# A change to a kernel

A Trainium2 kernel in Tile for eight cores. Each change is traced through the code before it is run; then its result is given, and at the end why.

## The inputs

From the reference program:

~~~python
kernel_name = 'mk_seq_preln_d1_jaxref_r8_6cd500'
~~~

The reference program's inputs, by name, type and shape, before any split over the cores:

~~~text
L0_attn_x: bfloat16 [4, 512, 256]
L0_attn_Wq: bfloat16 [256, 256]
L0_attn_Wk: bfloat16 [256, 256]
L0_attn_Wv: bfloat16 [256, 256]
L0_attn_Wo: bfloat16 [256, 256]
L0_attn_lq1: bfloat16 [8]
L0_attn_lk1: bfloat16 [8]
L0_attn_lq2: bfloat16 [8]
L0_attn_lk2: bfloat16 [8]
L0_ffn_router_weight: bfloat16 [16, 256]
L0_ffn_e_bias: bfloat16 [16]
L0_ffn_w_up: bfloat16 [16, 256, 128]
L0_ffn_w_down: bfloat16 [16, 128, 256]
L0_ffn_shared_up: bfloat16 [256, 512]
L0_ffn_shared_down: bfloat16 [512, 256]
~~~

## The kernel

This version passes the check below.

~~~python
import math
import numpy as np
import concourse.bass as bass
import concourse.tile as tile
from concourse import mybir
from concourse.libnrt import PhysicalAddress, get_dma_mask_from_physical, logical_to_physical_core_id
BF = mybir.dt.bfloat16
F32 = mybir.dt.float32
I16 = mybir.dt.int16
ALU = mybir.AluOpType
AF = mybir.ActivationFunctionType
AX = mybir.AxisListType
LAMBDA_INIT = 0.8 - 0.6 * math.exp(-0.3 * 12)
EPS = 1e-5
N_WARM = 8
PE_, ACT_, DVE_ = mybir.EngineType.PE, mybir.EngineType.Activation, mybir.EngineType.DVE
def route(k, node, logical):
    first = logical - logical % 8
    phys = [logical_to_physical_core_id(first + r, node, trn_type="TRN2") for r in range(8)]
    masks = []
    for p in phys:
        free = get_dma_mask_from_physical(p, phys[0])
        masks.append(sum(1 << e for e in range(16) if free >> e & 1))
    rank = logical % 8
    assert phys[rank] == k % 128
    return rank, PhysicalAddress.from_phys(phys[0]), masks[rank], sum(m.bit_count() for m in masks)
def input_shard_spec():
    return {"L0_attn_x": (("core_a", "core_b"), None, None)}
def _mask_table():
    k = np.arange(128)[:, None]
    i = np.arange(64)[None, :]
    big = np.float32(3.3895e38)
    return np.stack([np.where(k <= 2 * i + h, big, np.float32(0)) for h in range(2)]).astype(np.float32)
def kernel(tc, ins, outs):
    nc = tc.nc
    out = outs[0]
    x = ins["L0_attn_x"]
    pid = nc.partition_id()
    h = pid % 2
    mask_dram = nc.inline_tensor(_mask_table(), name="mask_tab")
    hv = np.zeros((128, 8), np.float32)
    for p in range(128):
        hv[p, (p % 32) // 8] = 8 ** -0.5
        hv[p, 4 + p // 32] = 1.0
    hv_dram = nc.inline_tensor(hv, name="hv_tab")
    tie_dram = nc.inline_tensor((-np.arange(16, dtype=np.float32) * 2.0 ** -22)[None], name="tie_tab")
    from contextlib import ExitStack
    with ExitStack() as es:
        cst = es.enter_context(tc.sbuf_pool(name="cst", bufs=1))
        wk = es.enter_context(tc.sbuf_pool(name="wk", bufs=2))
        pp = es.enter_context(tc.sbuf_pool(name="pp", bufs=8))
        psc = es.enter_context(tc.psum_pool(name="psc", bufs=2))
        ppo = es.enter_context(tc.psum_pool(name="ppo", bufs=1))
        ppd = es.enter_context(tc.psum_pool(name="ppd", bufs=1))
        pms = es.enter_context(tc.psum_pool(name="pms", bufs=2))
        nc.scalar.preload_act_table_set("natural_log_exp_and_others")
        zt = cst.tile([128, 512], BF, name="zt")
        nc.vector.memset(zt[:], 0.0)
        pz_ = ppo.tile([128, 512], F32, name="po")
        for i in range(N_WARM):
            nc.tensor.matmul(pz_[:], lhsT=zt[:, 0:128], rhs=zt[:], start=True, stop=True)
        xt = cst.tile([128, 4, 256], BF, name="xt")
        xv = x[0].rearrange("(t p) d -> p t d", p=128)
        nc.sync.dma_start(out=xt[:, 0:2], in_=xv[:, 0:2])
        nc.scalar.dma_start(out=xt[:, 2:4], in_=xv[:, 2:4])
        def load_w(name, eng, rows, cols):
            t = cst.tile([128, rows // 128, cols], BF, name=name)
            eng.dma_start(out=t[:], in_=ins[name].rearrange("(k p) c -> p k c", p=128))
            return t
        wq = load_w("L0_attn_Wq", nc.sync, 256, 256)
        wkk = load_w("L0_attn_Wk", nc.scalar, 256, 256)
        hvt = cst.tile([128, 8], F32, name="hvt")
        nc.sync.dma_start(out=hvt[:], in_=hv_dram[:])
        wv = load_w("L0_attn_Wv", nc.sync, 256, 256)
        lv = cst.tile([128, 4, 8], BF, name="lv")
        for i, n in enumerate(("L0_attn_lq1", "L0_attn_lk1", "L0_attn_lq2", "L0_attn_lk2")):
            nc.sync.dma_start(out=lv[:, i], in_=ins[n][:].partition_broadcast(128))
        ident = cst.tile([128, 128], BF, name="ident")
        nc.gpsimd.memset(ident[:], 1.0)
        nc.gpsimd.affine_select(
            out=ident[:], in_=ident[:], pattern=[[-1, 128]], compare_op=ALU.is_equal,
            fill=0.0, base=0, channel_multiplier=1,
        )
        epst = cst.tile([128, 1], F32, name="epst")
        nc.vector.memset(epst[:], EPS)
        lnli = cst.tile([128, 1], F32, name="lnli")
        nc.vector.memset(lnli[:], math.log(1.0 - LAMBDA_INIT))
        mask = cst.tile([128, 64], BF, name="mask")
        nc.gpsimd.dma_start(out=mask[:], in_=mask_dram[bass.ds(h, 1)].rearrange("o k i -> (o k) i"))
        VA = cst.tile([128, 4, 16, 17], BF, name="VA")
        nc.gpsimd.memset(VA[:, :, :, 16:17], 1.0)
        PZ = []
        for i in range(2):
            pz = cst.tile([128, 16, 128], BF, name=f"PZ{i}")
            nc.gpsimd.memset(pz[:, :, 0:64], 0.0)
            PZ.append(pz)
        wup = cst.tile([128, 2, 20, 128], BF, name="wup")
        wupv = ins["L0_ffn_w_up"].rearrange("e (k p) i -> p k e i", p=128)
        wo = load_w("L0_attn_Wo", nc.sync, 256, 256)
        for k in range(2):
            nc.sync.dma_start(out=wup[:, k, 0:16], in_=wupv[:, k])
        rw = cst.tile([16, 256], BF, name="rw")
        nc.sync.dma_start(out=rw[:], in_=ins["L0_ffn_router_weight"][:, :])
        nc.sync.dma_start(
            out=wup[:, :, 16:20].rearrange("p k e i -> p k (e i)"),
            in_=ins["L0_ffn_shared_up"].rearrange("(k p) i -> p k i", p=128),
        )
        wdn = cst.tile([128, 20, 256], BF, name="wdn")
        nc.sync.dma_start(out=wdn[:, 0:16], in_=ins["L0_ffn_w_down"].rearrange("e i d -> i e d"))
        nc.sync.dma_start(
            out=wdn[:, 16:20], in_=ins["L0_ffn_shared_down"].rearrange("(e i) d -> i e d", i=128)
        )
        bias = cst.tile([128, 16], BF, name="bias")
        nc.sync.dma_start(out=bias[:], in_=ins["L0_ffn_e_bias"][:].partition_broadcast(128))
        tie = cst.tile([128, 16], F32, name="tie")
        nc.sync.dma_start(out=tie[:], in_=tie_dram[0].partition_broadcast(128))
        xq = cst.tile([128, 2, 256], BF, name="xq")
        xqv = x[0].rearrange("(u p hh) d -> u p hh d", u=2, hh=2)
        for u in range(2):
            nc.gpsimd.dma_start(out=xq[:, u], in_=xqv[u][:, bass.ds(h, 1)].rearrange("p o d -> p (o d)"))
        every = cst.tile([128, 2, 8, 256], BF, name="every")
        nc.sync.dma_start(
            out=every[:].rearrange("p u (a b) d -> p (u a) (b d)", b=2),
            in_=zt[:].unsqueeze(1).to_broadcast([128, 8, 512]),
        )
        xT = cst.tile([128, 2, 512], BF, name="xT")
        KT = cst.tile([128, 2, 512], BF, name="KT")
        KM = cst.tile([128, 2, 4, 512], BF, name="KM")
        nc.gpsimd.memset(KM[:, :, :, 256:512], 0.0)
        QM = cst.tile([128, 2, 4, 256], BF, name="QM")
        mv1 = cst.tile([128, 4, 2], F32, name="mv1")
        ln1 = cst.tile([128, 4], F32, name="ln1")
        rs1 = cst.tile([128, 4], F32, name="rs1")
        st1 = cst.tile([128, 4, 6], F32, name="st1")
        def p_stats(t):
            nc.vector.bn_stats(out=st1[:, t], in_=xt[:, t])
        def p_rstd(u):
            for t in (2 * u, 2 * u + 1):
                nc.vector.bn_aggr(out=mv1[:, t], in_=st1[:, t])
            s = slice(2 * u, 2 * u + 2)
            nc.scalar.activation(out=ln1[:, s], in_=mv1[:, s, 1], func=AF.Ln, bias=epst[:])
            nc.scalar.activation(out=rs1[:, s], in_=ln1[:, s], func=AF.Exp, scale=-0.5)
        def p_xT(u):
            xh = wk.tile([128, 2, 256], BF, name="xh")
            pt = pms.tile([128, 2, 256], BF, name="ms")
            for t in range(2):
                tt = 2 * u + t
                nc.vector.tensor_scalar(
                    out=xh[:, t], in0=xt[:, tt], scalar1=mv1[:, tt, 0:1], scalar2=rs1[:, tt : tt + 1],
                    op0=ALU.subtract, op1=ALU.mult,
                )
                for k in range(2):
                    nc.tensor.transpose(
                        pt[:, k, 128 * t : 128 * t + 128], xh[:, t, 128 * k : 128 * k + 128], ident[:]
                    )
            us = slice(256 * u, 256 * u + 256)
            nc.vector.tensor_copy(out=xT[:, :, us], in_=pt[:])
        xTd = xT[:].rearrange("p k (i hh) -> p k i hh", hh=2)
        def p_kq(u, c, pk, pq):
            us = slice(256 * u, 256 * u + 256)
            uq = slice(128 * u, 128 * u + 128)
            cs = slice(128 * c, 128 * c + 128)
            for k in range(2):
                nc.tensor.matmul(
                    pk, lhsT=wkk[:, k, cs], rhs=xT[:, k, us], start=(k == 0), stop=(k == 1),
                )
            for k in range(2):
                nc.tensor.matmul(
                    pq, lhsT=wq[:, k, cs], rhs=xTd[:, k, uq, bass.ds(h, 1)],
                    start=(k == 0), stop=(k == 1),
                )
        def p_q_masked(u, c, pq):
            nc.vector.tensor_tensor(
                out=QM[:, c, :, 128 * u : 128 * u + 128], in0=pq.unsqueeze(1).to_broadcast([128, 4, 128]),
                in1=hvt[:, 0:4].unsqueeze(2).to_broadcast([128, 4, 128]), op=ALU.mult,
            )
        def p_v(u, eng):
            pv = pms.tile([128, 2, 256], F32, name="ms")
            for t in range(2):
                for k in range(2):
                    nc.tensor.matmul(
                        pv[:, t], lhsT=xT[:, k, 256 * u + 128 * t : 256 * u + 128 * t + 128],
                        rhs=wv[:, k], start=(k == 0), stop=(k == 1),
                    )
            eng(out=VA[:, 2 * u : 2 * u + 2, :, 0:16], in_=pv[:].rearrange("p t (v e) -> p t v e", e=16))
        with tc.manual_schedule(engines={PE_, ACT_, DVE_}):
            p_stats(0)
            p_stats(1)
            p_rstd(0)
            p_stats(2)
            p_stats(3)
            p_xT(0)
            pk0 = pms.tile([128, 256], F32, name="ms")
            pq0 = ppd.tile([128, 128], F32, name="pd")
            p_kq(0, 0, pk0[:], pq0[:])
            for r in range(4):
                nc.scalar.activation(
                    out=KM[:, 0, r, 0:256], in_=pk0[:], func=AF.Copy, scale=hvt[:, 4 + r : 5 + r],
                )
            p_q_masked(0, 0, pq0[:])
            p_rstd(1)
            pk1 = pms.tile([128, 256], F32, name="ms")
            pq1 = ppo.tile([128, 128], F32, name="po")
            p_kq(0, 1, pk1[:], pq1[:])
            p_q_masked(0, 1, pq1[:])
            nc.vector.tensor_copy(out=KT[:, 1, 0:256], in_=pk1[:])
            p_v(0, nc.vector.tensor_copy)
            for r in range(4):
                nc.vector.tensor_scalar(
                    out=KM[:, 1, r, 0:256], in0=KT[:, 1, 0:256], scalar1=hvt[:, 4 + r : 5 + r], scalar2=None,
                    op0=ALU.mult,
                )
        def prep1():
            p_xT(1)
            pk = pms.tile([128, 2, 256], F32, name="ms")
            pq = ppd.tile([128, 2, 128], F32, name="pd")
            for c in range(2):
                p_kq(1, c, pk[:, c], pq[:, c])
            nc.vector.tensor_copy(out=KT[:, :, 256:512], in_=pk[:])
            for c in range(2):
                p_q_masked(1, c, pq[:, c])
            for r in range(4):
                rs_ = slice(32 * r, 32 * r + 32)
                nc.gpsimd.tensor_copy(out=KM[rs_, :, r, 256:512], in_=KT[rs_, :, 256:512])
            p_v(1, nc.vector.tensor_copy)
        nlam = cst.tile([128, 1], F32, name="nlam")
        wrT = cst.tile([128, 2, 16], BF, name="wrT")
        biast = cst.tile([128, 16], F32, name="biast")
        def small_consts():
            lp = cst.tile([128, 2, 8], F32, name="lp")
            lvv = lv[:].rearrange("p (a b) e -> p a b e", b=2)
            nc.gpsimd.tensor_tensor(out=lp[:], in0=lvv[:, :, 0], in1=lvv[:, :, 1], op=ALU.mult)
            ls = cst.tile([128, 2], F32, name="ls")
            nc.vector.tensor_reduce(out=ls[:], in_=lp[:], axis=AX.X, op=ALU.add)
            le = cst.tile([128, 2], F32, name="le")
            nc.scalar.activation(out=le[:], in_=ls[:], func=AF.Exp)
            nc.vector.scalar_tensor_tensor(
                out=nlam[:], in0=le[:, 1:2], scalar=-LAMBDA_INIT, in1=le[:, 0:1],
                op0=ALU.add, op1=ALU.subtract,
            )
            pr = pms.tile([128, 2, 16], BF, name="ms")
            for k in range(2):
                nc.tensor.transpose(pr[:, k], rw[:, 128 * k : 128 * k + 128], ident[0:16, 0:16])
            nc.vector.tensor_scalar(out=wrT[:], in0=pr[:], scalar1=-1.0, scalar2=None, op0=ALU.mult)
            nc.gpsimd.tensor_tensor(out=biast[:], in0=bias[:], in1=tie[:], op=ALU.add)
        rms_ss = cst.tile([128, 2, 16], F32, name="rms_ss")
        att = cst.tile([128, 2, 16, 16], F32, name="att")
        y = cst.tile([128, 2, 256], BF, name="y")
        def attention(u, c):
            def apply_mask(ap, n, pool):
                m = mask[:].unsqueeze(1).to_broadcast([128, n, 64])
                if not pool:
                    nc.vector.tensor_tensor(out=ap, in0=ap, in1=m, op=ALU.min)
                else:
                    i = ap.bitcast(I16)
                    nc.gpsimd.tensor_tensor(out=i, in0=i, in1=m.bitcast(I16), op=ALU.min)
            po = ppo.tile([128, 16, 17], F32, name="po")
            started = [False]
            def pv_mm(P, j, kb, hd):
                nc.tensor.matmul(
                    po[:, hd], lhsT=P[:, j], rhs=VA[:, kb, 8 * c + hd // 2],
                    start=not started[0], stop=True, skip_group_check=True,
                )
                started[0] = True
            def odd_unit(kb):
                ps = psc.tile([128, 4, 4, 64], F32, name="sc")
                for r in range(4):
                    nc.tensor.matmul(
                        ps[:, r], lhsT=KM[:, c, r, 128 * kb : 128 * kb + 128],
                        rhs=QM[:, c, :, 128 * u + 64 : 128 * u + 128],
                        start=True, stop=True,
                    )
                P = PZ[c]
                nc.scalar.activation(
                    out=P[:, :, 64:128], in_=ps[:].rearrange("p r v q -> p (r v) q"), func=AF.Exp,
                )
                apply_mask(P[:, :, 64:128], 16, True)
                for hd in range(16):
                    pv_mm(P, hd, kb, hd)
            def full_unit(kb, rp):
                ps = psc.tile([128, 2, 512], F32, name="sc")
                for rr in range(2):
                    nc.tensor.matmul(
                        ps[:, rr], lhsT=KM[:, c, 2 * rp + rr, 128 * kb : 128 * kb + 128],
                        rhs=QM[:, c, :, 128 * u : 128 * u + 128],
                        start=True, stop=True,
                    )
                P = pp.tile([128, 8, 128], BF, name="P")
                nc.scalar.activation(
                    out=P[:].rearrange("p a q -> p (a q)"),
                    in_=ps[:].rearrange("p a n -> p (a n)"), func=AF.Exp,
                )
                if kb == 2 * u:
                    apply_mask(P[:, :, 0:64], 8, u == 1)
                for j in range(8):
                    pv_mm(P, j, kb, 8 * rp + j)
            def norm(rp):
                hs = slice(8 * rp, 8 * rp + 8)
                rec = wk.tile([128, 8], F32, name="rec")
                nc.vector.reciprocal(out=rec[:], in_=po[:, hs, 16])
                on = wk.tile([128, 8, 16], F32, name="on")
                nc.vector.tensor_tensor(
                    out=on[:], in0=po[:, hs, 0:16],
                    in1=rec[:].unsqueeze(2).to_broadcast([128, 8, 16]), op=ALU.mult,
                )
                onv = on[:].rearrange("p (a s) e -> p a s e", s=2)
                vs = slice(8 * c + 4 * rp, 8 * c + 4 * rp + 4)
                av = att[:, u, vs]
                nc.vector.scalar_tensor_tensor(
                    out=av, in0=onv[:, :, 1], scalar=nlam[:, 0:1], in1=onv[:, :, 0],
                    op0=ALU.mult, op1=ALU.add,
                )
                sq = wk.tile([128, 4, 16], F32, name="sq")
                nc.vector.tensor_tensor(out=sq[:], in0=av, in1=av, op=ALU.mult)
                nc.vector.tensor_reduce(out=rms_ss[:, u, vs], in_=sq[:], axis=AX.X, op=ALU.add)
            if u == 0:
                full_unit(0, 0)
                full_unit(0, 1)
                odd_unit(1)
                return norm
            else:
                odd_unit(3)
                for kb in (2, 1, 0):
                    full_unit(kb, 0)
                    if kb == 0:
                        norm(0)
                    full_unit(kb, 1)
                norm(1)
        def att_scale(u):
            lnr = wk.tile([128, 16], F32, name="lnr")
            nc.scalar.activation(out=lnr[:], in_=rms_ss[:, u], func=AF.Ln, scale=1.0 / 16, bias=epst[:])
            rr_ = wk.tile([128, 16], F32, name="rr_")
            nc.scalar.activation(out=rr_[:], in_=lnr[:], func=AF.Exp, scale=-0.5, bias=lnli[:])
            an = wk.tile([128, 16, 16], BF, name="an")
            nc.vector.tensor_tensor(
                out=an[:], in0=att[:, u], in1=rr_[:].unsqueeze(2).to_broadcast([128, 16, 16]), op=ALU.mult
            )
            return an
        class St:
            pass
        def post_a(u):
            S = St()
            S.u = u
            S.tail = u == 1
            pool, tag = (psc, "sc") if S.tail else (pms, "ms")
            an = att_scale(u)
            anf = an[:].rearrange("p v e -> p (v e)")
            pa = pool.tile([128, 2, 128], BF, name=tag)
            for k in range(2):
                nc.tensor.transpose(pa[:, k], anf[:, 128 * k : 128 * k + 128], ident[:])
            aT = wk.tile([128, 2, 128], BF, name="aT")
            nc.vector.tensor_copy(out=aT[:], in_=pa[:])
            pw = pool.tile([128, 256], F32, name=tag)
            for k in range(2):
                nc.tensor.matmul(pw[:], lhsT=aT[:, k], rhs=wo[:, k], start=(k == 0), stop=(k == 1))
            x1 = S.x1 = wk.tile([128, 256], F32, name="x1")
            nc.vector.tensor_tensor(out=x1[:], in0=pw[:], in1=xq[:, u], op=ALU.add)
            st = wk.tile([128, 6], F32, name="st")
            mv = wk.tile([128, 2], F32, name="mv")
            nc.vector.bn_stats(out=st[:], in_=x1[:])
            nc.vector.bn_aggr(out=mv[:], in_=st[:])
            xh = wk.tile([128, 2, 256], BF, name="x2hl")
            nc.vector.tensor_scalar(out=xh[:, 0], in0=x1[:], scalar1=mv[:, 0:1], scalar2=None, op0=ALU.subtract)
            nc.vector.scalar_tensor_tensor(
                out=xh[:, 1], in0=x1[:], scalar=mv[:, 0:1], in1=xh[:, 0], op0=ALU.subtract, op1=ALU.subtract,
            )
            ln = wk.tile([128, 1], F32, name="ln")
            nc.scalar.activation(out=ln[:], in_=mv[:, 1:2], func=AF.Ln, bias=epst[:])
            rs = wk.tile([128, 1], F32, name="rs")
            nc.scalar.activation(out=rs[:], in_=ln[:], func=AF.Exp, scale=-0.5)
            rs2 = S.rs2 = wk.tile([128, 1], F32, name="rs2")
            nc.scalar.activation(out=rs2[:], in_=ln[:], func=AF.Exp, scale=-1.0)
            x2T = S.x2T = wk.tile([128, 2, 2, 128], BF, name="x2T")
            px = pool.tile([128, 2, 2, 128], BF, name=tag)
            for s in range(2):
                for k in range(2):
                    nc.tensor.transpose(px[:, s, k], xh[:, s, 128 * k : 128 * k + 128], ident[:])
                if S.tail and s == 0:
                    nc.scalar.copy(out=x2T[:, s], in_=px[:, s])
                else:
                    nc.vector.tensor_copy(out=x2T[:, s], in_=px[:, s])
            plg = pool.tile([128, 16], F32, name=tag)
            for i, (s, k) in enumerate(((0, 0), (0, 1), (1, 0), (1, 1))):
                nc.tensor.matmul(plg[:], lhsT=x2T[:, s, k], rhs=wrT[:, k], start=(i == 0), stop=(i == 3))
            ex = wk.tile([128, 16], F32, name="ex")
            nc.scalar.activation(out=ex[:], in_=plg[:], func=AF.Exp, scale=rs[:, 0:1])
            scr = wk.tile([128, 16], F32, name="scr")
            nc.vector.tensor_scalar(out=ex[:], in0=ex[:], scalar1=1.0, scalar2=None, op0=ALU.add)
            nc.vector.reciprocal(out=scr[:], in_=ex[:])
            s8 = wk.tile([128, 4, 2, 4], F32, name="s8")
            nc.vector.tensor_tensor(
                out=s8[:], in0=scr[:].rearrange("p (g o e) -> p g o e", g=4, o=1).to_broadcast([128, 4, 2, 4]),
                in1=biast[:].rearrange("p (g o e) -> p g o e", g=4, o=1).to_broadcast([128, 4, 2, 4]), op=ALU.add,
            )
            s8f = s8[:].rearrange("p g o e -> p g (o e)")
            prs = wk.tile([128, 4, 2, 4], F32, name="prs")
            for d in range(2):
                nc.vector.tensor_tensor(
                    out=prs[:, :, d], in0=s8f[:, :, 0:4], in1=s8f[:, :, 1 + d : 5 + d], op=ALU.add
                )
            gs = wk.tile([128, 8], F32, name="gs")
            nc.gpsimd.memset(gs[:, 4:8], -1e30)
            nc.vector.tensor_reduce(
                out=gs[:, 0:4], in_=prs[:].rearrange("p g d e -> p g (d e)"), axis=AX.X, op=ALU.max
            )
            g8 = wk.tile([128, 8], F32, name="g8")
            nc.vector.max(out=g8[:], in_=gs[:])
            gm = wk.tile([128, 4], F32, name="gm")
            nc.vector.tensor_scalar(out=gm[:], in0=gs[:, 0:4], scalar1=g8[:, 1:2], scalar2=None, op0=ALU.is_ge)
            ms_ = wk.tile([128, 4, 4], F32, name="ms_")
            nc.vector.tensor_tensor(
                out=ms_[:], in0=s8f[:, :, 0:4], in1=gm[:].unsqueeze(2).to_broadcast([128, 4, 4]), op=ALU.mult
            )
            msf = ms_[:].rearrange("p a b -> p (a b)")
            nc.vector.tensor_tensor(out=msf, in0=msf, in1=tie[:], op=ALU.add)
            m8 = wk.tile([128, 8], F32, name="m8")
            nc.vector.max(out=m8[:], in_=msf)
            cb = S.cb = wk.tile([128, 16], BF, name="cb")
            den = wk.tile([128, 1], F32, name="den")
            nc.vector.scalar_tensor_tensor(
                out=cb[:], in0=msf, scalar=m8[:, 1:2], in1=scr[:], op0=ALU.is_ge, op1=ALU.mult,
                accum_out=den[:],
            )
            w = S.w = wk.tile([128, 1], F32, name="w")
            nc.vector.tensor_scalar(out=den[:], in0=den[:], scalar1=1e-20, scalar2=None, op0=ALU.add)
            nc.vector.reciprocal(out=den[:], in_=den[:])
            nc.vector.tensor_tensor(out=w[:], in0=den[:], in1=rs2[:], op=ALU.mult)
            return S
        def post_up(S):
            tail = S.tail
            pd = S.pd = ppd.tile([128, 2, 256], F32, name="pd")
            n_g = 8 if tail else 4
            S.acts = []
            for e0, n in [(16, 4)] + [(e0, n_g) for e0 in range(0, 16, n_g)]:
                ph = (psc if tail else pms).tile([128, n, 128], F32, name="sc" if tail else "ms")
                for e in range(n):
                    for k in range(2):
                        nc.tensor.matmul(
                            ph[:, e], lhsT=wup[:, k, e0 + e], rhs=S.x2T[:, 0, k],
                            start=(k == 0), stop=(k == 1),
                        )
                r = wk.tile([128, n, 128], BF, name="r", bufs=6)
                q = wk.tile([128, n, 128], BF, name="q", bufs=6)
                if tail:
                    nc.scalar.activation(out=r[:], in_=ph[:], func=AF.Relu)
                    if e0 == 16:
                        nc.vector.tensor_tensor(out=q[:], in0=r[:], in1=r[:], op=ALU.mult)
                    else:
                        nc.scalar.activation(out=q[:], in_=r[:], func=AF.Square)
                else:
                    nc.vector.tensor_scalar(out=r[:], in0=ph[:], scalar1=0.0, scalar2=None, op0=ALU.max)
                    nc.gpsimd.tensor_tensor(out=q[:], in0=r[:], in1=r[:], op=ALU.mult)
                if e0 == 16:
                    for e in range(4):
                        nc.tensor.matmul(
                            pd[:, 1], lhsT=q[:, e], rhs=wdn[:, 16 + e], start=(e == 0), stop=(e == 3),
                            skip_group_check=True,
                        )
                    x1s = S.x1s = wk.tile([128, 256], F32, name="x1s")
                    nc.vector.scalar_tensor_tensor(
                        out=x1s[:], in0=pd[:, 1], scalar=S.rs2[:, 0:1], in1=S.x1[:], op0=ALU.mult, op1=ALU.add,
                    )
                else:
                    S.acts += [(e1, q[:, e1 - e0 : e1 - e0 + 4]) for e1 in range(e0, e0 + n_g, 4)]
        def post_down(S):
            for e1, q in S.acts:
                pc = pms.tile([128, 4, 128], F32, name="ms")
                for e in range(4):
                    nc.tensor.matmul(
                        pc[:, e], lhsT=S.cb[:, e1 + e : e1 + e + 1].to_broadcast([128, 128]), rhs=ident[:],
                        start=True, stop=True,
                    )
                a = wk.tile([128, 4, 128], BF, name="a")
                if S.tail and e1 >= 4:
                    cbt = wk.tile([128, 4, 128], BF, name="cbt")
                    nc.scalar.copy(out=cbt[:], in_=pc[:])
                    nc.vector.tensor_tensor(out=a[:], in0=q, in1=cbt[:], op=ALU.mult)
                else:
                    nc.vector.tensor_tensor(out=a[:], in0=q, in1=pc[:], op=ALU.mult)
                for e in range(4):
                    nc.tensor.matmul(
                        S.pd[:, 0], lhsT=a[:, e], rhs=wdn[:, e1 + e], start=False,
                        stop=(e1 + e == 15), skip_group_check=True,
                    )
            nc.vector.scalar_tensor_tensor(
                out=y[:, S.u], in0=S.pd[:, 0], scalar=S.w[:, 0:1], in1=S.x1s[:], op0=ALU.mult, op1=ALU.add,
            )
        norm = attention(0, 0)
        prep1()
        small_consts()
        norm(0)
        norm(1)
        norm = attention(0, 1)
        norm(0)
        norm(1)
        S0 = post_a(0)
        attention(1, 0)
        attention(1, 1)
        post_up(S0)
        post_down(S0)
        S1 = post_a(1)
        post_up(S1)
        post_down(S1)
        ov = out.rearrange("b (u p hh) d -> u p b (hh d)", u=2, hh=2)
        with tc.collective(replica_groups=[list(range(8))], shared_outs=[every[:]], sems=2) as cc:
            for u in range(2):
                for arm in tc.SwitchCoreId([mybir.EngineType.Pool], n=256):
                    rank, root, mask_, total = route(int(arm), arm.node_id_4, arm.logical)
                    cc.remote_dma(
                        every[:, u, rank], y[:, u], remote_sem=cc.sems[u], pid=root.pnc,
                        routing_id=root.rid, dma_engine_mask=mask_,
                    )
                    if rank == 0:
                        cc.wait_inc(cc.sems[u], total, acquire=[every[:, u]])
            for u in range(2):
                (nc.sync, nc.scalar)[u].dma_start(
                    out=ov[u], in_=every[:, u].rearrange("p (b hh) d -> p b (hh d)", hh=2)
                )
~~~

## The check

Each version is built for the chip and then run in the instruction-level simulator with its race detector on. The run must end, and the outputs must be finite and agree with the reference within bounds. A version can fail by a data race, a semaphore race, a deadlock, NaN or inf, wrong values, a read of memory that it has not written, or a refusal by the build. The simulator fills memory that was never written with NaN and refuses most reads of bytes that still belong to an earlier tile. Tile gives a tile its slot at its first write; tiles of one tag take their slots in the order in which the code first writes them, while other ready work may be reordered; a deadlock over slots is found when the kernel is built. The race detector takes semaphore waits and drains, with what follows from them, as order. Queue order serves between TensorE's matmuls and transposes, except in the row-tile case below; on another engine it does not order a compute instruction's write after an earlier compute instruction's read, whatever the distance. It also counts as data races, when nothing orders them, two engines on one PSUM bank and 32-partition quadrant, reads included; two matmuls from different row tiles of one tiling mode into one bank and quadrant; and two Pool instructions in which different Q7 cores both read or both write the same 16 partitions, the cores being counted from each operand's start partition. A wait on an engine's compute instruction covers its earlier compute instructions. Most reads of SBUF or PSUM bytes last written under another tensor's name are refused, padding included.

## Change 1, to the kernel above

~~~diff
--- before.py
+++ after.py
@@ -156,17 +156,17 @@
             us = slice(256 * u, 256 * u + 256)
             nc.vector.tensor_copy(out=xT[:, :, us], in_=pt[:])
         xTd = xT[:].rearrange("p k (i hh) -> p k i hh", hh=2)
-        def p_kq(u, c, pk, pq):
-            us = slice(256 * u, 256 * u + 256)
-            uq = slice(128 * u, 128 * u + 128)
-            cs = slice(128 * c, 128 * c + 128)
+        def p_k(u, c, pk):
             for k in range(2):
                 nc.tensor.matmul(
-                    pk, lhsT=wkk[:, k, cs], rhs=xT[:, k, us], start=(k == 0), stop=(k == 1),
-                )
+                    pk, lhsT=wkk[:, k, 128 * c : 128 * c + 128], rhs=xT[:, k, 256 * u : 256 * u + 256],
+                    start=(k == 0), stop=(k == 1),
+                )
+        def p_q(u, c, pq):
             for k in range(2):
                 nc.tensor.matmul(
-                    pq, lhsT=wq[:, k, cs], rhs=xTd[:, k, uq, bass.ds(h, 1)],
+                    pq, lhsT=wq[:, k, 128 * c : 128 * c + 128],
+                    rhs=xTd[:, k, 128 * u : 128 * u + 128, bass.ds(h, 1)],
                     start=(k == 0), stop=(k == 1),
                 )
         def p_q_masked(u, c, pq):
@@ -192,7 +192,8 @@
             p_xT(0)
             pk0 = pms.tile([128, 256], F32, name="ms")
             pq0 = ppd.tile([128, 128], F32, name="pd")
-            p_kq(0, 0, pk0[:], pq0[:])
+            p_k(0, 0, pk0[:])
+            p_q(0, 0, pq0[:])
             for r in range(4):
                 nc.scalar.activation(
                     out=KM[:, 0, r, 0:256], in_=pk0[:], func=AF.Copy, scale=hvt[:, 4 + r : 5 + r],
@@ -201,7 +202,8 @@
             p_rstd(1)
             pk1 = pms.tile([128, 256], F32, name="ms")
             pq1 = ppo.tile([128, 128], F32, name="po")
-            p_kq(0, 1, pk1[:], pq1[:])
+            p_k(0, 1, pk1[:])
+            p_q(0, 1, pq1[:])
             p_q_masked(0, 1, pq1[:])
             nc.vector.tensor_copy(out=KT[:, 1, 0:256], in_=pk1[:])
             p_v(0, nc.vector.tensor_copy)
@@ -212,16 +214,20 @@
                 )
         def prep1():
             p_xT(1)
+            yield
+            pq = ppd.tile([128, 2, 128], F32, name="pd")
             pk = pms.tile([128, 2, 256], F32, name="ms")
-            pq = ppd.tile([128, 2, 128], F32, name="pd")
             for c in range(2):
-                p_kq(1, c, pk[:, c], pq[:, c])
+                p_q(1, c, pq[:, c])
+            for c in range(2):
+                p_k(1, c, pk[:, c])
+            p_q_masked(1, 0, pq[:, 0])
             nc.vector.tensor_copy(out=KT[:, :, 256:512], in_=pk[:])
-            for c in range(2):
-                p_q_masked(1, c, pq[:, c])
             for r in range(4):
                 rs_ = slice(32 * r, 32 * r + 32)
                 nc.gpsimd.tensor_copy(out=KM[rs_, :, r, 256:512], in_=KT[rs_, :, 256:512])
+            p_q_masked(1, 1, pq[:, 1])
+            yield
             p_v(1, nc.vector.tensor_copy)
         nlam = cst.tile([128, 1], F32, name="nlam")
         wrT = cst.tile([128, 2, 16], BF, name="wrT")
@@ -246,55 +252,21 @@
         rms_ss = cst.tile([128, 2, 16], F32, name="rms_ss")
         att = cst.tile([128, 2, 16, 16], F32, name="att")
         y = cst.tile([128, 2, 256], BF, name="y")
-        def attention(u, c):
-            def apply_mask(ap, n, pool):
-                m = mask[:].unsqueeze(1).to_broadcast([128, n, 64])
-                if not pool:
-                    nc.vector.tensor_tensor(out=ap, in0=ap, in1=m, op=ALU.min)
-                else:
-                    i = ap.bitcast(I16)
-                    nc.gpsimd.tensor_tensor(out=i, in0=i, in1=m.bitcast(I16), op=ALU.min)
-            po = ppo.tile([128, 16, 17], F32, name="po")
-            started = [False]
-            def pv_mm(P, j, kb, hd):
-                nc.tensor.matmul(
-                    po[:, hd], lhsT=P[:, j], rhs=VA[:, kb, 8 * c + hd // 2],
-                    start=not started[0], stop=True, skip_group_check=True,
-                )
-                started[0] = True
-            def odd_unit(kb):
-                ps = psc.tile([128, 4, 4, 64], F32, name="sc")
-                for r in range(4):
-                    nc.tensor.matmul(
-                        ps[:, r], lhsT=KM[:, c, r, 128 * kb : 128 * kb + 128],
-                        rhs=QM[:, c, :, 128 * u + 64 : 128 * u + 128],
-                        start=True, stop=True,
-                    )
-                P = PZ[c]
-                nc.scalar.activation(
-                    out=P[:, :, 64:128], in_=ps[:].rearrange("p r v q -> p (r v) q"), func=AF.Exp,
-                )
-                apply_mask(P[:, :, 64:128], 16, True)
-                for hd in range(16):
-                    pv_mm(P, hd, kb, hd)
-            def full_unit(kb, rp):
-                ps = psc.tile([128, 2, 512], F32, name="sc")
-                for rr in range(2):
-                    nc.tensor.matmul(
-                        ps[:, rr], lhsT=KM[:, c, 2 * rp + rr, 128 * kb : 128 * kb + 128],
-                        rhs=QM[:, c, :, 128 * u : 128 * u + 128],
-                        start=True, stop=True,
-                    )
-                P = pp.tile([128, 8, 128], BF, name="P")
-                nc.scalar.activation(
-                    out=P[:].rearrange("p a q -> p (a q)"),
-                    in_=ps[:].rearrange("p a n -> p (a n)"), func=AF.Exp,
-                )
-                if kb == 2 * u:
-                    apply_mask(P[:, :, 0:64], 8, u == 1)
-                for j in range(8):
-                    pv_mm(P, j, kb, 8 * rp + j)
-            def norm(rp):
+        def apply_mask(ap, n, pool):
+            m = mask[:].unsqueeze(1).to_broadcast([128, n, 64])
+            if not pool:
+                nc.vector.tensor_tensor(out=ap, in0=ap, in1=m, op=ALU.min)
+            else:
+                i = ap.bitcast(I16)
+                nc.gpsimd.tensor_tensor(out=i, in0=i, in1=m.bitcast(I16), op=ALU.min)
+        class Half:
+            def __init__(self, u, c, order, norms):
+                self.u, self.c, self.po = u, c, None
+                self.units = [Unit(self, kb, rp) for kb, rp in order]
+                self.left = [sum(1 for t in self.units if t.rp in (None, rp)) for rp in range(2)]
+                self.norms = norms
+            def norm(self, rp):
+                u, c, po = self.u, self.c, self.po
                 hs = slice(8 * rp, 8 * rp + 8)
                 rec = wk.tile([128, 8], F32, name="rec")
                 nc.vector.reciprocal(out=rec[:], in_=po[:, hs, 16])
@@ -313,19 +285,61 @@
                 sq = wk.tile([128, 4, 16], F32, name="sq")
                 nc.vector.tensor_tensor(out=sq[:], in0=av, in1=av, op=ALU.mult)
                 nc.vector.tensor_reduce(out=rms_ss[:, u, vs], in_=sq[:], axis=AX.X, op=ALU.add)
-            if u == 0:
-                full_unit(0, 0)
-                full_unit(0, 1)
-                odd_unit(1)
-                return norm
-            else:
-                odd_unit(3)
-                for kb in (2, 1, 0):
-                    full_unit(kb, 0)
-                    if kb == 0:
-                        norm(0)
-                    full_unit(kb, 1)
-                norm(1)
+        class Unit:
+            def __init__(self, half, kb, rp):
+                self.half, self.kb, self.rp = half, kb, rp
+                self.masked = kb >= 2 * half.u
+                self.delay = 1
+                if self.masked:
+                    self.delay = 3 if half.u == 1 or rp is None else 2
+            def scores(self):
+                u, c, kb = self.half.u, self.half.c, self.kb
+                ks = slice(128 * kb, 128 * kb + 128)
+                if self.rp is None:
+                    ps = psc.tile([128, 4, 4, 64], F32, name="sc")
+                    for r in range(4):
+                        nc.tensor.matmul(
+                            ps[:, r], lhsT=KM[:, c, r, ks], rhs=QM[:, c, :, 128 * u + 64 : 128 * u + 128],
+                            start=True, stop=True,
+                        )
+                    self.P = PZ[c]
+                    P = self.P[:, :, 64:128]
+                    nc.scalar.activation(out=P, in_=ps[:].rearrange("p r v q -> p (r v) q"), func=AF.Exp)
+                    apply_mask(P, 16, True)
+                else:
+                    ps = psc.tile([128, 2, 512], F32, name="sc")
+                    for rr in range(2):
+                        nc.tensor.matmul(
+                            ps[:, rr], lhsT=KM[:, c, 2 * self.rp + rr, ks],
+                            rhs=QM[:, c, :, 128 * u : 128 * u + 128], start=True, stop=True,
+                        )
+                    self.P = pp.tile([128, 8, 128], BF, name="P")
+                    nc.scalar.activation(
+                        out=self.P[:].rearrange("p a q -> p (a q)"),
+                        in_=ps[:].rearrange("p a n -> p (a n)"), func=AF.Exp,
+                    )
+                    if self.masked:
+                        apply_mask(self.P[:, :, 0:64], 8, u == 1)
+            def pv(self):
+                H = self.half
+                first = H.po is None
+                if first:
+                    H.po = ppo.tile([128, 16, 17], F32, name="po")
+                rps = (0, 1) if self.rp is None else (self.rp,)
+                for rp in rps:
+                    for j in range(8):
+                        hd = 8 * rp + j
+                        nc.tensor.matmul(
+                            H.po[:, hd], lhsT=self.P[:, hd if self.rp is None else j],
+                            rhs=VA[:, self.kb, 8 * H.c + hd // 2],
+                            start=first, stop=True, skip_group_check=True,
+                        )
+                        first = False
+                    H.left[rp] -= 1
+                for rp in range(2):
+                    if H.left[rp] == 0 and rp not in H.norms:
+                        H.norms.append(rp)
+                        H.norm(rp)
         def att_scale(u):
             lnr = wk.tile([128, 16], F32, name="lnr")
             nc.scalar.activation(out=lnr[:], in_=rms_ss[:, u], func=AF.Ln, scale=1.0 / 16, bias=epst[:])
@@ -338,18 +352,19 @@
             return an
         class St:
             pass
-        def post_a(u):
-            S = St()
+        def post_a(S, u):
             S.u = u
             S.tail = u == 1
             pool, tag = (psc, "sc") if S.tail else (pms, "ms")
             an = att_scale(u)
             anf = an[:].rearrange("p v e -> p (v e)")
+            yield
             pa = pool.tile([128, 2, 128], BF, name=tag)
             for k in range(2):
                 nc.tensor.transpose(pa[:, k], anf[:, 128 * k : 128 * k + 128], ident[:])
             aT = wk.tile([128, 2, 128], BF, name="aT")
             nc.vector.tensor_copy(out=aT[:], in_=pa[:])
+            yield
             pw = pool.tile([128, 256], F32, name=tag)
             for k in range(2):
                 nc.tensor.matmul(pw[:], lhsT=aT[:, k], rhs=wo[:, k], start=(k == 0), stop=(k == 1))
@@ -371,6 +386,7 @@
             rs2 = S.rs2 = wk.tile([128, 1], F32, name="rs2")
             nc.scalar.activation(out=rs2[:], in_=ln[:], func=AF.Exp, scale=-1.0)
             x2T = S.x2T = wk.tile([128, 2, 2, 128], BF, name="x2T")
+            yield
             px = pool.tile([128, 2, 2, 128], BF, name=tag)
             for s in range(2):
                 for k in range(2):
@@ -379,6 +395,7 @@
                     nc.scalar.copy(out=x2T[:, s], in_=px[:, s])
                 else:
                     nc.vector.tensor_copy(out=x2T[:, s], in_=px[:, s])
+            yield
             plg = pool.tile([128, 16], F32, name=tag)
             for i, (s, k) in enumerate(((0, 0), (0, 1), (1, 0), (1, 1))):
                 nc.tensor.matmul(plg[:], lhsT=x2T[:, s, k], rhs=wrT[:, k], start=(i == 0), stop=(i == 3))
@@ -425,13 +442,14 @@
             nc.vector.tensor_scalar(out=den[:], in0=den[:], scalar1=1e-20, scalar2=None, op0=ALU.add)
             nc.vector.reciprocal(out=den[:], in_=den[:])
             nc.vector.tensor_tensor(out=w[:], in0=den[:], in1=rs2[:], op=ALU.mult)
-            return S
+            S.done = True
         def post_up(S):
             tail = S.tail
             pd = S.pd = ppd.tile([128, 2, 256], F32, name="pd")
             n_g = 8 if tail else 4
             S.acts = []
             for e0, n in [(16, 4)] + [(e0, n_g) for e0 in range(0, 16, n_g)]:
+                yield
                 ph = (psc if tail else pms).tile([128, n, 128], F32, name="sc" if tail else "ms")
                 for e in range(n):
                     for k in range(2):
@@ -485,21 +503,43 @@
             nc.vector.scalar_tensor_tensor(
                 out=y[:, S.u], in0=S.pd[:, 0], scalar=S.w[:, 0:1], in1=S.x1s[:], op0=ALU.mult, op1=ALU.add,
             )
-        norm = attention(0, 0)
-        prep1()
-        small_consts()
-        norm(0)
-        norm(1)
-        norm = attention(0, 1)
-        norm(0)
-        norm(1)
-        S0 = post_a(0)
-        attention(1, 0)
-        attention(1, 1)
-        post_up(S0)
+        F = lambda kb: [(kb, 0), (kb, 1)]
+        halves = [
+            Half(0, 0, F(0) + [(1, None)], []),
+            Half(0, 1, [(1, None)] + F(0), []),
+            Half(1, 0, F(1) + [(3, None)] + F(2) + F(0), []),
+            Half(1, 1, [(3, None)] + F(2) + F(1) + F(0), []),
+        ]
+        units = [t for H in halves for t in H.units]
+        S0, S1 = St(), St()
+        p1, a0, u0 = prep1(), post_a(S0, 0), post_up(S0)
+        steps = {
+            1: [p1], 2: [p1], 3: [p1], 6: [small_consts], 9: [a0], 10: [a0], 12: [a0], 13: [a0], 15: [a0, u0],
+            16: [u0], 17: [u0], 18: [u0], 19: [u0],
+        }
+        with tc.manual_schedule(engines={PE_}):
+            for i, t in enumerate(units):
+                t.scores()
+                for j in range(i):
+                    if j + units[j].delay == i:
+                        units[j].pv()
+                for f in steps.get(i, []):
+                    if callable(f):
+                        f()
+                    else:
+                        next(f, None)
+            n = len(units)
+            for j, t in enumerate(units):
+                if j + t.delay >= n:
+                    t.pv()
+        for f in (p1, a0, u0):
+            for _ in f:
+                pass
+        for _ in post_a(S1, 1):
+            pass
         post_down(S0)
-        S1 = post_a(1)
-        post_up(S1)
+        for _ in post_up(S1):
+            pass
         post_down(S1)
         ov = out.rearrange("b (u p hh) d -> u p b (hh d)", u=2, hh=2)
         with tc.collective(replica_groups=[list(range(8))], shared_outs=[every[:]], sems=2) as cc:
~~~

### Trace

1. The hunks in order.
 - `p_kq` splits into `p_k` and `p_q`, same operands.
 - The u=0 prologue calls both in the old order.
 - `prep1` becomes a generator with two yields. `pq` (tag "pd") is now written before `pk` (tag "ms"), and the two `p_q_masked` calls move around the `KT` copy.
 - `attention` becomes `Half` and `Unit`: `scores` (tags "sc", "P", `PZ`), `pv` (tag "po"), `norm`.
 - `post_a` and `post_up` become generators.
 - The driver emits units under `tc.manual_schedule(engines={PE_})` with delayed `pv`, then drains the generators, then runs `post_a(S1, 1)`, `post_down(S0)`, `post_up(S1)`, `post_down(S1)`.

2. Unit list. Half(0,0): i=0 (0,0), 1 (0,1), 2 (1,None). Half(0,1): 3 (1,None), 4 (0,0), 5 (0,1). Half(1,0): 6 (1,0), 7 (1,1), 8 (3,None), 9 (2,0), 10 (2,1), 11 (0,0), 12 (0,1). Half(1,1): 13 (3,None), 14, 15 (kb 2), 16, 17 (kb 1), 18, 19 (kb 0). n=20. `masked = kb >= 2*u`: for u=0 all are masked; for u=1, kb 2 and 3. Delays: units 0, 1 are 2; 2 and 3 are 3; 4, 5 are 2; 6, 7 are 1; 8, 9, 10 are 3; 11, 12 are 1; 13, 14, 15 are 3; 16–19 are 1.

3. `pv` times: 0→2, 1→3, 2→5, 3→6, 4→6, 5→7, 6→7, 7→8, 8→11, 9→12, 10→13, 11→12, 12→13, 13→16, 14→17, 15→18, 16→17, 17→18, 18→19, 19→20. The last goes to the tail loop (19+1>=20); 18+1=19 runs in the loop only. No unit is run twice or missed.

4. Does a new "po" tile displace one still in use? The tag has one bank. Half 0's last pv is at i=5, with norms there: `left` is [2,2]; unit 0 at i=2 gives [1,2], unit 1 at i=3 gives [1,1], unit 2 at i=5 gives [0,0], so norm(0) and norm(1) follow. Half 1 first writes at i=6. Its units 3, 4 run at i=6 (j order 3 then 4): left [1,1] then [0,1], so norm(0). At i=7 unit 5 makes norm(1), then unit 6 opens half 2, since j ascends. Half 2 has left [4,4]. Unit 12 and unit 10 run at i=13: j=10 then 12, both rp 1; rp 0 ends at i=12 (units 9, 11). All done by 13. Half 3 opens at i=16. No overlap.

5. Does `start=first` clear bits of a live group? The first matmul per half starts the bank, the rest add or overwrite by the cleared bits. Columns 16*17*4=1088 bytes fit one bank. The Trainium skill's PSUM page says a flags-0 matmul overwrites where the bit is clear. Half 1 opens with the odd unit's rp 0, hd 0, covering all 16 heads. Closed.

6. Norm reads `po` while later matmuls still write other columns: at i=6 norm(0) of half 1 is traced before unit 5's pv at i=7. Tile serialises same-bank pairs, so this is order only; PE waits for DVE.

7. Does norm read `nlam` before it is written? `nlam` is written in `small_consts` in `steps[6]`, after the pvs at i=6. The first norm calls are at i=5 (half 0, rp 0 and 1), and at i=6 norm(0) of half 1 comes in the j loop, before the steps loop. So `scalar=nlam[:, 0:1]` is traced at i=5 ahead of any writer of `nlam`. In the old code `small_consts()` stood before `norm(0)`.
 Can any line write it earlier? `nlam = cst.tile([128, 1], F32, name="nlam")` only declares. No memset. Three norms (half 0 both, half 1 rp 0) read it in program order before its write.

8. Recheck of the count at i=5: j + delay == 5 holds for j=2 (delay 3: `rp is None`), and j=3 needs 6, j=4 needs 6. `H.left` for half 0 is `sum(t.rp in (None, rp))` = 2 each: units 0 and 2 for rp 0, 1 and 2 for rp 1. Unit 2 at i=5 zeroes both. `rp not in H.norms` with `norms=[]` is true, so `H.norm(0)` is called at i=5. The read precedes the write.

9. What does Tile do with it? Dependencies follow access in trace order, so the read has no writer and the later write becomes a write after read. A tile gets its slot at its first write; a read of a tile with no slot yet either is refused when built or returns unwritten bytes. Either way the memory was never written. NaN would follow into `att`, but the read is met before an output.

10. Remaining places. `prep1` at i=1 to 3: `KM[..256:512]` for u=1 and `QM` columns 128–255 come at i=2, before i=6. `VA` blocks 2, 3 come at i=3, first used by kb 2, 3 at i=11. KM kb=1 is from the prologue. "pd" tag: prologue pq0, then prep1's pq, then `post_up(S0)`, then S1, each ended before the next. `wrT` and `biast` come at i=6, before `post_a(S0)` uses them from i=13.

11. `post_a(S0)` nexts: i=9 att_scale, 10 pa, 12 pw, 13 px, 15 plg to the end; then u0 starts at 15, running to its first yield with `pd` created; i=16–19 give the shared group and three more, and the drain after the loop gives the fourth. `S.acts` is complete before `post_down(S0)`. "r"/"q" have 6 bufs for five groups of S0, whose four routed q live until `post_down(S0)`; S1's begin after it. `post_a(S1, 1)` before `post_down(S0)`: `wk` has two bufs, so S0's x2T, cb, w, rs2 and S1's coexist. `pd` of S1 is created after S0's last read.

12. Queue: `PZ[c]` reuse by unit 8 (i=8) after unit 2's pv (i=5), and unit 13 after unit 3's pv at i=6: ordered. "P" has 8 slots with delay at most 3.

13. Weighing: the PSUM tags and generators close. The read of `nlam` at i=5 before `small_consts` at i=6 is certain on every schedule, since tracing order is fixed. The forecast is a read of memory never written.

Verdict before the run: it reads memory that it has not written, or goes out of bounds (chance of passing: 4 in 100).

### Result

The version read memory that it had not written, or went out of bounds.

~~~text
concourse.bass_interp.WorkerFailure: Worker process crashed during simulation: 1 (exit code 1), 2 (exit code 1), 3 (exit code 1), 4 (exit code 1), 5 (exit code 1), 6 (exit code 1), 7 (exit code 1), 8 (exit code 1)
Worker 1 raised RuntimeError: Attempt to read data for sbuf tensor nlam_247 (id: 37) accessed memory that's uninitialized
(The other workers' errors are in this exception's `raised`, and on stderr.)
~~~

## Trying a fix

Step 7 found the fault: `nlam_247` is the `nlam` tile, read by half 0's `norm` in pass 5, before `6: [small_consts]` traces its writer. A repair must trace `small_consts` by pass 4, since each pass runs its `pv` calls before its steps.

~~~diff
--- before.py
+++ after.py
@@ -515,5 +515,5 @@
         p1, a0, u0 = prep1(), post_a(S0, 0), post_up(S0)
         steps = {
-            1: [p1], 2: [p1], 3: [p1], 6: [small_consts], 9: [a0], 10: [a0], 12: [a0], 13: [a0], 15: [a0, u0],
+            1: [p1], 2: [p1], 3: [p1], 4: [small_consts], 9: [a0], 10: [a0], 12: [a0], 13: [a0], 15: [a0, u0],
             16: [u0], 17: [u0], 18: [u0], 19: [u0],
         }
~~~

Pass 4 now writes `nlam` before the first `norm` in pass 5, so every reader depends on the writer. The tile `pr` takes an "ms" slot after `prep1` has traced its last use of that tag in pass 3 and before `post_a(S0, 0)` uses it in pass 10, so no new cycle over slots appears. The remaining risk is a fault of the new PE order that the early stop hid; the counts of units, banks and slots show none. Chance of passing: 88 in 100.

The patched version was refused by the build.

~~~text
(TensorTensor: I-282)Source Kernel "test_kernel:timed_kernel"File "kernel.py",line 261 [ERROR] [NCC_EBIR039] Integer operation min with dtype int16 not supported on Pool engine - This operation/dtype combination is not supported on Pool engine. Bitwise ops (and, or, xor, not) are only supported on DVE for 32-bit integers. abs_value_int is a unary op and not valid for TensorTensor.
~~~

### A second try, on top of the first

The first fault is gone: `nlam_247` is no longer named, and the build now refuses something else. The message names a TensorTensor, I-282, at line 261: `min` with dtype int16 on Pool. That line is the `nc.gpsimd.tensor_tensor` of `apply_mask`, on `ap.bitcast(I16)`. It stands unchanged in the starting kernel, so neither the order of the units nor the first patch made it; why it was accepted there, the message does not show. `apply_mask` takes this branch for every odd unit (`True`) and for kb 2 with `u == 1`. A repair needs an engine and dtype that are accepted. The other branch does the same minimum on VectorE in bfloat16, and for outputs of `Exp`, which are never negative, both give the same values. `I16` operands occur nowhere else.

~~~diff
--- before.py
+++ after.py
@@ -253,11 +253,7 @@
         att = cst.tile([128, 2, 16, 16], F32, name="att")
         y = cst.tile([128, 2, 256], BF, name="y")
-        def apply_mask(ap, n, pool):
+        def apply_mask(ap, n):
             m = mask[:].unsqueeze(1).to_broadcast([128, n, 64])
-            if not pool:
-                nc.vector.tensor_tensor(out=ap, in0=ap, in1=m, op=ALU.min)
-            else:
-                i = ap.bitcast(I16)
-                nc.gpsimd.tensor_tensor(out=i, in0=i, in1=m.bitcast(I16), op=ALU.min)
+            nc.vector.tensor_tensor(out=ap, in0=ap, in1=m, op=ALU.min)
         class Half:
             def __init__(self, u, c, order, norms):
@@ -306,5 +302,5 @@
                     P = self.P[:, :, 64:128]
                     nc.scalar.activation(out=P, in_=ps[:].rearrange("p r v q -> p (r v) q"), func=AF.Exp)
-                    apply_mask(P, 16, True)
+                    apply_mask(P, 16)
                 else:
                     ps = psc.tile([128, 2, 512], F32, name="sc")
@@ -320,5 +316,5 @@
                     )
                     if self.masked:
-                        apply_mask(self.P[:, :, 0:64], 8, u == 1)
+                        apply_mask(self.P[:, :, 0:64], 8)
             def pv(self):
                 H = self.half
~~~

No int16 operand remains, so the refused instruction cannot be built. All masks run as the bfloat16 minimum that the two units of kb 0 in each u = 0 half already used. Both SBUF inputs start at partition 0, and no tile or bank is added. VectorE gains eight instructions, two for each `c` in odd units and two for each `c` at kb 2, less none. What remains is a refusal or race that the message hid. Chance of passing: 84 in 100.

The patched version passed the check.

The run confirms that both patches together pass; the patched version was not run on a chip. They cure both faults. "A repair must trace `small_consts` by pass 4" is too strict: it is enough that the `nlam` write is traced before the first `norm`, by moving that write alone ahead of pass 5's `pv` calls or by tracing the early norms after it. "The first fault is gone" was not shown by a build refusal; the last run shows it. Given up is Pool's share of the masking. Bfloat16 on Pool was not tried.

## Why change 1 failed

The rule: Tile takes dependencies from the order in which the code traces accesses, so a read traced ahead of a tile's only write has no writer to wait for. What protected these lines before was the place of the call `small_consts()`, ahead of the first `norm`.

By the code a chip would be harmed: the three reads would take whatever bytes lay there, spoiling entries 0 to 11 of 16 in `att[:, 0]` (not run).

The second fault has another rule, which the build's refusal gives: Pool takes no integer `min` on int16 in a TensorTensor. The line came from the starting kernel, not from the change.

The trace in hindsight. The trace's forecast was right, and step 7 decided it; step 8's recount agrees with the code.

Step 10 says that `wrT` and `biast` come "before `post_a(S0)` uses them from i=13". The calls at i=9, 10, 12 and 13 end with the `px` copies; `plg`, the first reader of `wrT`, and the reader of `biast` come at i=15, as step 11 lists.

Step 9 left open whether such a read "is refused when built or returns unwritten bytes". In the run it was the simulator that refused the read.

The trace did not look at the operand types that Pool takes. The build named that fault only in the first try's run, though the starting kernel has the same instruction and is given as passing; the runs do not explain the difference. The patched version avoids the instruction.

To carry over. When straight-line calls become a step table with delayed work, compute the trip at which each constant is first read, including reads fired by counters inside other calls, and compare it with the trip that writes it, noting which runs first within a trip.
